# A change to a kernel

A Trainium2 kernel in Tile. Each change is traced through the code before it is run; then its result is given, and at the end why.

## The inputs

From the reference program:

~~~python
kernel_name = 'mk_macaron_d2_jaxref_r8_d865b0'
~~~

The reference program's inputs, by name, type and shape:

~~~text
L0_attn_x: float32 [8, 256, 128]
L0_attn_Wq: float32 [128, 128]
L0_attn_Wk: float32 [128, 128]
L0_attn_Wv: float32 [128, 128]
L0_attn_Wo: float32 [128, 128]
L0_attn_Wbeta: float32 [16, 128]
L0_attn_rms_weight: float32 [128]
L0_ffn_gate_w: float32 [8, 128]
L0_ffn_gate_b: float32 [8]
L0_ffn_w1: float32 [8, 128, 512]
L0_ffn_b1: float32 [8, 512]
L0_ffn_w2: float32 [8, 512, 128]
L0_ffn_b2: float32 [8, 128]
L1_attn_w_qkv: float32 [128, 384]
L1_attn_w_out: float32 [128, 128]
L1_attn_b_out: float32 [128]
L1_attn_gamma: float32 [128]
L1_attn_beta: float32 [128]
L1_ffn_Wg: float32 [128, 8]
L1_ffn_W1: float32 [8, 128, 256]
L1_ffn_W2: float32 [8, 256, 128]
~~~

## The kernel

This version passes the check below. Parts that the changes do not touch are left out, as marked.

~~~python
from contextlib import ExitStack
import concourse.bass as bass
import concourse.tile as tile
from concourse.ap import dram_disjoint_views
from concourse import mybir
from concourse.masks import make_identity
from concourse._compat import with_exitstack
F32 = mybir.dt.float32
I32 = mybir.dt.int32
BF16 = mybir.dt.bfloat16
AF = mybir.ActivationFunctionType
ALU = mybir.AluOpType
AX = mybir.AxisListType
# ... lines 14 to 19 stand in the diff
SL = P // B
NT = S // SL
TB = 4
NB = NT // TB
BW = TB * P
CT = TB * SL
F0, F1 = 512, 256
CHUNKS = [(0, 3), (3, 4), (7, 4), (11, 3), (14, 2)]
BANKS = {"h": 3, "y": 2, "m": 2, "f": 1, "gates": 1}
CAP = B * S // E
SORTED = NT // 2
EPS = 1e-5
QSCALE = 1.0 / HD**0.5
LAGS = {"pe": 0.5, "act": 0.3, "dve": 0.2, "pool": 0.2, "sp": 2.5}
class Weave:
    def __init__(self, load):
        self.table, self.load = None, load
        self.free = dict.fromkeys(("pe", "act", "dve", "pool", "sp"), 0.0)
        self.done = {}
        self.now = 0.0
        self.streams, self.at, self.nexts, self.ranks, self.rank = [], [], [], [], 0
    def also(self, engine, us, lag=0.2):
        self.free[engine] = max(self.now, self.free[engine]) + us
        return self.free[engine] + lag
    def mark(self, key, us=None):
        self.done[key] = self.now if us is None else us
    def spawn(self, stream, rank=None):
        self.ranks.append(self.rank if rank is None else rank)
        self.streams.append(stream)
        self.at.append(self.now)
        self.nexts.append(next(stream, None))
    def run(self, streams):
        for rank, s in streams:
            self.spawn(s, rank)
        streams, at, nexts = self.streams, self.at, self.nexts
        while any(n is not None for n in nexts):
            best = None
            for i, n in enumerate(nexts):
                if n is None:
                    continue
                if n[0] in self.free:
                    start = max(at[i], self.free[n[0]])
                elif n[0] == "until":
                    start = max(at[i], n[1])
                elif n in self.done:
                    start = max(at[i], self.done[n])
                else:
                    continue
                if best is None or (start, -self.ranks[i], at[i]) < best[:3]:
                    best = start, -self.ranks[i], at[i], i
# ... lines 70 to 83 left out
            at[i] = self.now = start
            nexts[i] = next(streams[i], None)
@with_exitstack
def kernel_body(ctx: ExitStack, tc: tile.TileContext, a: dict, out: bass.AP):
    nc = tc.nc
    act, dve, pe, pool = nc.scalar, nc.vector, nc.tensor, nc.gpsimd
    const = ctx.enter_context(tc.tile_pool(name="const", bufs=1))
    work = ctx.enter_context(tc.tile_pool(name="work", bufs=2))
    small = ctx.enter_context(tc.tile_pool(name="small", bufs=3))
    psum = {}
    x = const.tile([P, NT, D], F32, name="x")
# ... lines 95 to 103 left out
    ident = const.tile([P, P], F32, name="ident")
    make_identity(nc, ident)
# ... lines 106 to 112 left out
    for e in range(E):
        pool.memset(rev[:, e : e + 1], float(E - e))
    earlier = const.tile([P, P], F32, name="earlier")
    pool.affine_select(
        out=earlier, in_=ones, compare_op=ALU.is_gt, fill=0.0, base=0, pattern=[[1, P]],
        channel_multiplier=-1,
    )
    row = const.tile([P, 4], I32, name="row")
    pool.iota(row, pattern=[[0, 4]], base=0, channel_multiplier=1)
    col = const.tile([P, 4], I32, name="col")
    pool.iota(col, pattern=[[1, 4]], base=0, channel_multiplier=0)
    part = const.tile([P, 4], F32, name="part")
    x1 = const.tile([P, NT, D], F32, name="x1")
# ... lines 126 to 133 left out
    def slots_of(n, k=2):
        return (k * n * P + E * (P - 1)) // P
# ... lines 136 to 141 left out
    def woven(dram, moe, pools):
        scan_room = pools.enter_context(ExitStack())
        scan = scan_room.enter_context(tc.tile_pool(name="scan", bufs=2))
        weave = Weave(act.preload_act_table_set)
        also, mark = weave.also, weave.mark
# ... lines 147 to 150 left out
        def vec(n):
            return "dve", 0.07 + 0.00105 * n, 0.14
        tile_no = const.tile([P, slots_of(NT)], F32, name="tile_no")
        pool.iota(
            tile_no, pattern=[[1, slots_of(NT)]], base=0, channel_multiplier=0,
            allow_small_or_imprecise_dtypes=True,
        )
        before = const.tile([E, 2, E], F32, name="before")
        pool.memset(before, 1.0)
        pool.affine_select(
            out=before[:, 1, :], in_=before[:, 1, :], compare_op=ALU.is_ge, fill=0.0, base=0,
            pattern=[[1, E]], channel_multiplier=-1,
# ... lines 163 to 178 left out
        for sign, base in ((1, 0), (-1, HD - 1)):
            pool.affine_select(
                out=heads_of, in_=heads_of, compare_op=ALU.is_ge, fill=0.0, base=base,
                pattern=[[-sign * HD, NH]], channel_multiplier=sign,
# ... lines 183 to 187 left out
        pool.affine_select(
            out=sooner, in_=sooner, compare_op=ALU.is_gt, fill=0.0, base=0, pattern=[[1, E], [-1, E]],
            channel_multiplier=0,
# ... lines 191 to 205 left out
        sorted_tiles = {key: slots_of(sizes[key]) for key in calls if key in is_sorted}
# ... lines 207 to 221 left out
        def statistics(src, n, name, tag, bufs=1):
# ... lines 223 to 234 left out
        def layer_norm(dst, src, n, name, tag, bufs=1):
# ... lines 236 to 244 left out
        most = max(n for _, n in calls.values())
        def flat(shape, n, name, tag, dt, bufs, nt=None):
# ... lines 247 to 303 left out
        def transposed(src, m, name, tag):
            b = yield from acquire("m")
            yield "pe", 0.15 * m
            pt = bank("m", b, [P, TB, P], f"pt{name}")
# ... lines 308 to 314 left out
        def gates(key):
            t0, n = calls[key]
            name = "g" + "".join(map(str, key))
            xs = x[:, t0 : t0 + n]
            c = chosen[key] = {}
            def own(shape, tag, dt=F32):
                return flat(shape, n, f"{tag}{name}", tag, dt, 1)
            def kept(shape, tag):
# ... lines 323 to 354 left out
            for g in range(0, n, TB):
                m = min(TB, n - g)
                big = [
                    moe.tile([P, TB, E, E], F32, name=f"big{name}_{g}_{k}", tag=f"big{k}", bufs=1)[:, :m]
# ... lines 359 to 399 left out
        def turned_gates(key, g, m):
# ... lines 401 to 407 left out
            for i in range(m):
                pe.transpose(pg[:, i, :], gate[:, g + i, :], ident)
# ... lines 410 to 414 left out
        def biasing(key):
# ... lines 416 to 423 left out
            xs = x[:, t0 : t0 + m, :]
            yield vec(m * D)
            dve.tensor_tensor(xs, xs, pb[:, :m], ALU.add)
            mark(("free", "m", b))
            mark(("biased", key))
        def route(key, then=None):
            c = chosen[key]
            n = sizes[key]
            K = c["o"].shape[1]
            name = "r" + "".join(map(str, key))
            nt = slots_of(n, K)
            both = c["both"]
            def own(shape, tag, dt=F32):
                return flat(shape, n, f"{tag}{name}", tag, dt, 1, nt)
            def kept(shape, tag, dt=I32):
                return flat(shape, n, f"{tag}{name}", f"{tag}k", dt, 2, nt)
            b = yield from acquire("m")
            yield "pe", 0.15 * n
            pc = bank("m", b, [P, most + 2, E], f"pc{name}")
            counts = pc[:E, most, 0:1]
            for i in range(n):
                pe.matmul(counts, lhsT=both[:, i, :], rhs=ones[:, 0:1], start=i == 0, stop=i == n - 1)
            over = moe.tile([E, most], F32, name=f"over{name}", tag="over", bufs=1)[:, :n]
            yield vec(n)
            dve.scalar_tensor_tensor(
                over, tile_no[:E, :n], float(P), counts.to_broadcast([E, n]), ALU.mult, ALU.is_lt
            )
            tiles = moe.tile([E, 1], F32, name=f"tiles{name}", tag="tiles", bufs=1)
            yield vec(n)
            dve.tensor_reduce(tiles, over, AX.X, ALU.add)
            tb = moe.tile([E, P], F32, name=f"tb{name}", tag="tb", bufs=1)
            yield vec(P)
            dve.tensor_scalar(tb, ones[:E, :], tiles, None, ALU.mult)
            yield "pe", 0.2 * n + 0.2
            end = pc[:, most + 1, :]
# ... lines 459 to 467 left out
            sel = moe.tile([P, 2, most, E], F32, name=f"sel{name}", tag="sel", bufs=1)[:, :K, :n, :]
            yield vec(K * n * E)
            dve.tensor_tensor(
                sel, place.unsqueeze(1).to_broadcast([P, K, n, E]), c["o"], ALU.mult
            )
            slot = kept([P, 2 * n], "slot")[:, : K * n]
            yield vec(K * n * E)
            with nc.allow_low_precision("whole numbers below 4096"):
                dve.tensor_reduce(slot.rearrange("p (k n) -> p k n", k=K), sel, AX.X, ALU.add)
            past = own([P, nt, E], "past")
            yield vec(nt * E)
            dve.tensor_tensor(
                past, tile_no[:, :nt].unsqueeze(2).to_broadcast([P, nt, E]), bc_mid(end, nt), ALU.is_ge
            )
            mark(("free", "m", b))
            te = own([P, nt], "te")
            yield vec(nt * E)
            dve.tensor_reduce(te, past, AX.X, ALU.add)
            tei = kept([P, nt], "tei")
            yield vec(nt)
            dve.tensor_scalar(tei, te, float(E - 1), None, ALU.min)
            slots = [slot[:, k * n : (k + 1) * n] for k in range(K)]
            c.update(slots=slots, te=tei)
            mark(("expert", key))
            weave.spawn(scattering(key, slots))
            if then:
                yield from then
        def scattering(key, slots):
            c = chosen[key]
            n = sizes[key]
# ... lines 498 to 527 stand in the diff
        WB = 8
        W2 = moe.tile([P, E, F0], F32, name="W2", tag="W2", bufs=1)
        loaded = []
        released = [0]
        taken = [0]
        users = []
        def experts_of(key, t, engine):
            m = min(TB, sorted_tiles[key] - t)
            _, values = nc.values_load_multi_w_load_instructions(
                chosen[key]["te"][0:1, t : t + m], engines=[engine], min_val=0, max_val=E - 1,
# ... lines 538 to 540 left out
        def loading():
            for key in [*calls, *("f0", "f1")]:
                sort = key in sorted_tiles
                if sort:
                    yield "expert", key
                for t in range(sorted_tiles[key] if sort else E):
                    k = len(loaded)
                    if key in calls or t % 2 == 0:
# ... lines 549 to 551 left out
                        room = moe.tile([P, F0 + n_f], F32, name=f"w{k}", tag="w", bufs=WB)
                    users[-1] = k
                    yield "sp", 0.9 if sort and t % TB == 0 else 0.4, 0
                    w = room
                    if sort:
                        if t % TB == 0:
                            es = experts_of(key, t, mybir.EngineType.SP)
                        if key in calls:
                            src = a["w0"][bass.ds(es[t % TB], 1)]
                        else:
                            src = a["w1"][bass.ds(es[t % TB], 1), :, :F1]
# ... lines 563 to 567 left out
                    mark(("weights", k), weave.now + 3.0)
                    if key == ("in", 0):
                        yield "sp", 0.4, 0
                        sync.dma_start(out=W2[:, t, :], in_=a["w02"][t])
                        mark(("second", t), weave.now + 3.0)
# ... lines 573 to 581 left out
        def second(e, f):
            if isinstance(e, int):
                return W2[:, e, f * D : (f + 1) * D]
            return W2[:, bass.ds(e, 1), f * D : (f + 1) * D].rearrange("p e d -> p (e d)")
        def second1(e, f):
# ... lines 587 to 589 left out
            return l1["W"][:, bass.ds(e, 1), cols].rearrange("p e d -> p (e d)")
# ... lines 591 to 608 left out
        def dense(key):
# ... lines 610 to 614 left out
            for e in range(E + 1):
# ... lines 616 to 618 left out
                if before:
                    if key == ("in", 0):
                        yield "second", e - 1
                    yb = yield from acquire("y")
                    py = bank("y", yb, [P, TB, D], f"py{name}_{e}")
                for f in range(n_f):
                    mine = range(f * n // n_f, (f + 1) * n // n_f) if before else ()
                    if e < E:
                        k = yield from acquire("h")
                    if mine:
                        yield "free", "h", before[2]
                    yield "pe", (e < E) * 0.22 * n + 0.9 * len(mine), 0.05
                    if e < E:
# ... lines 632 to 636 left out
                        weave.spawn(emptying(k, 0.2 + 0.13 * n, relu))
                        hs.append(h)
                    for i in mine:
                        for g in range(n_f):
                            pe.matmul(
                                py[:, i, :], lhsT=before[0][g][:, i * P : (i + 1) * P],
                                rhs=second(e - 1, g), start=g == 0, stop=g == n_f - 1,
                            )
                if before:
                    release()
                    products[key, e - 1] = py, yb
                    mark(("product", key, e - 1), weave.now + 0.3)
                before = hs, w, k
            mark(("through", key))
        def adding(key):
# ... lines 652 to 654 left out
            for e in range(E):
                yield "product", key, e
                py, k = products.pop((key, e))
                for i in range(n):
                    yield "dve", 0.28, 0.0
                    xs = x[:, t0 + i, :]
                    dve.scalar_tensor_tensor(xs, py[:, i, :], gate[:, i, e : e + 1], xs, ALU.mult, ALU.add)
                mark(("free", "y", k))
            yield "biased", key
            mark(("x", key))
        sources, turn_no = {}, []
        XB = 3
        def fetching():
            k = 0
            for key, nt in sorted_tiles.items():
                yield "routed", key
                for t in range(0, nt, TB):
                    if k >= XB:
# ... lines 673 to 682 stand in the diff
                    k += 1
        def experts(key):
            name, nt = "p" + "".join(map(str, key)), sorted_tiles[key]
            n_f = (F0 if key in calls else F1) // P
            us = 0.22 * n_f
            ys = dram_of[key][1]
            pending = None
            turned = {}
            def turn(g):
                if g * TB < nt:
                    yield "fetched", key, g
                    k = yield from acquire("h")
                    yield "pe", 0.6, 0.05
# ... lines 696 to 704 stand in the diff
            def store(k, y, py, t, m):
                yield "act", 0.6
                act.copy(y[:, :m], py[:, :m])
                mark(("free", "y", k))
                yield "sp", 0.4, 3.5
                t0 = t - m + 1
                sync.dma_start(
                    out=ys[t0 * P : (t + 1) * P].rearrange("(q p) d -> p q d", p=P), in_=y[:, :m]
# ... lines 713 to 718 stand in the diff
                if t % TB == 0:
                    yb = yield from acquire("y")
                    sums[t // TB] = yb, bank("y", yb, [P, TB, D], f"py{name}_{t}")
                yb, py = sums[t // TB]
                yield "free", "h", k
                yield "pe", us, 0.05
                for g in range(n_f):
                    pe.matmul(
# ... lines 727 to 733 stand in the diff
            yield from turn(0)
            for t in range(nt):
                if t % TB == 2:
                    yield from turn(t // TB + 1)
                if t % TB == 0:
                    es = experts_of(key, t, mybir.EngineType.PE)
                w = yield from take()
                k = yield from acquire("h")
                xT, source = turned[t // TB]
# ... lines 743 to 753 left out
                if key in calls:
                    weave.spawn(emptying(k, 1.15, relu))
                else:
                    weave.spawn(emptying(k, 0.4, gelu, GELU))
# ... lines 758 to 761 left out
        YG = 10
        BY_VECTOR = ("in", 1), ("out", n_c - 3), ("out", n_c - 2)
        def combining(key, parts):
# ... lines 765 to 769 left out
            def joined(what, g, m):
# ... lines 771 to 775 left out
                xs = x[:, t0 + g : t0 + g + m, :]
                if key in BY_VECTOR:
# ... lines 778 to 782 left out
                    dve.tensor_tensor(xs, xs, pb[:, :m], ALU.add)
                    mark(("free", "m", b))
                    for j in range(2 * g, 2 * (g + m)):
                        i, k = divmod(j, 2)
                        yield "got", key, j
                        yield "dve", 0.3, 0.0
                        dve.scalar_tensor_tensor(
                            x[:, t0 + i, :], got.pop(j), c["p"][k][:, i : i + 1], x[:, t0 + i, :], ALU.mult,
                            ALU.add,
# ... lines 792 to 795 left out
                for i in range(m):
                    gates = moe.tile([P, 2, P], F32, name=f"dg{name}_{g}_{i}", tag="dg")
                    for k in range(2):
                        yield "act", 0.28
                        act.activation(
                            gates[:, k, :], ident, AF.Copy, scale=c["p"][k][:, g + i : g + i + 1]
# ... lines 802 to 805 left out
                    for k in range(2):
                        j = 2 * (g + i) + k
                        pe.matmul(
                            pb[:, i, :], lhsT=gates[:, k, :], rhs=got.pop(j), start=False,
# ... lines 810 to 814 left out
                dve.tensor_tensor(xs, xs, pb[:, :m], ALU.add)
                mark(("free", "m", b))
                mark(("x", what))
            def back():
                for part in parts:
                    yield from joined(*part)
            weave.spawn(back())
            for j in range(2 * n):
                if j >= YG:
                    yield "back", key, j - YG
                yield "pool", 1.27, 0
                y = moe.tile([P, D], F32, name=f"yg{name}_{j}", tag="yg", bufs=YG)
                i, k = divmod(j, 2)
                pool.indirect_dma_start(
                    out=y, out_offset=None, in_=dram_of[key][1],
                    in_offset=bass.IndirectOffsetOnAxis(ap=c["slots"][k][:, i : i + 1], axis=0),
# ... lines 831 to 840 left out
        def prepare(c):
# ... lines 842 to 844 left out
            xn = work.tile([P, TB, D], F32, name=f"xn{name}", tag="xn0", bufs=1)
            xs = x[:, t0 : t0 + n]
# ... lines 847 to 857 left out
            pt = bank("m", b, [P, TB, P], f"pt{name}")
# ... lines 859 to 867 left out
            def relayout(i, pp, m, f, free, t):
# ... lines 869 to 873 left out
                sp = scan.tile([m, BW], F32, name=f"sp{name}_{i}", tag=f"sp{i % 2 if i < 3 else i}", bufs=1)
                flat_sp = sp[:, :w]
                sp = flat_sp.rearrange("m (b t) -> m b t", b=B)
# ... lines 877 to 1077 left out
        def finish(c):
# ... lines 1079 to 1128 left out
            for i in range(n):
                yield "dve", 0.28, 0.0
                xs = x[:, t0 + i, :]
                dve.scalar_tensor_tensor(xs, pw[:, i, :], ri[:, i : i + 1], xs, ALU.mult, ALU.add)
            mark(("finished", c))
        def routing():
            for key in calls:
                if key == ("in", 1):
                    weave.spawn(centring(0, gwT))
# ... lines 1138 to 1144 left out
        def tensor():
            for key in calls:
                yield from experts(key) if key in is_sorted else dense(key)
# ... lines 1148 to 1151 left out
        def combines():
            for key in calls:
# ... lines 1154 to 1157 left out
                elif key in is_sorted:
                    yield from combining(key, [(key, 0, calls[key][1])])
        def moving():
            yield "until", 200.0
            yield "sp", 0.4, 5.0
            sync.dma_start(out=rows1, in_=a["rows1"])
            for c, (t0, n) in enumerate(CHUNKS):
                yield "x", ("out", c)
                for b in range(B):
                    yield "sp", 0.4, 0
# ... lines 1168 to 1171 left out
                for half in range(2):
                    if not t0 < (half + 1) * NT // 2 <= t0 + n:
                        continue
                    yield "sp", 0.4, 2.5
                    sync.dma_start(
                        out=x1.rearrange("p (b q) d -> p q b d", q=2)[:, half],
                        in_=xd[:, half * P : (half + 1) * P, :].rearrange("b s d -> s b d"),
                    )
                    mark(("x1", half), weave.now + 2.5)
        l1 = {}
        def opening():
# ... lines 1183 to 1187 left out
            for e in range(E):
                yield "sp", 0.4, 1.0
# ... lines 1190 to 1195 left out
            bits = one([P, 10, 7], "bits", dt=I32)
# ... lines 1197 to 1203 left out
        def one(shape, name, tag=None, bufs=1, dt=F32):
            return l1["room"].tile(shape, dt, name=name, tag=tag or name, bufs=bufs)
        GROUPS = {
            "f0": [[2 * b + q for b in range(b0, b0 + TB)] for q in range(2) for b0 in (0, TB)],
            "f1": [list(range(i, i + TB)) for i in range(0, NT, TB)],
        }
        FEW = {"f0": (1, 3), "f1": (2, 3)}
        ALL = {"f0": (0, 2), "f1": (0, 1)}
        def few_of(key):
            return [t for k in FEW[key] for t in GROUPS[key][k]]
        def tiles_of(t, g):
            return t[:, g[0] : g[-1] + 1 : g[1] - g[0]]
        def heads(key):
# ... lines 1217 to 1225 stand in the diff
                yield "head", key, k
            yield from choosing(key)
        def head(key, k, g):
            c = chosen[key]
            if key == "f0":
                yield "x1", k // 2
            else:
                yield "attended", g[0] // 2
                yield "attended", g[-1] // 2
            dense_too = k in ALL[key]
            src = tiles_of(x1, g)
            name = f"{key}{k}"
            if dense_too:
                xn = moe.tile([P, TB * D], F32, name=f"xn{name}", tag=f"xn{TB}", bufs=1)
                xn = xn.rearrange("p (n d) -> p n d", d=D)
                m = ALL[key].index(k)
                yield "through", (unsorted[-2:] if key == "f0" else [("f0", 0), ("f0", 2)])[m]
                yield from head_norm(xn, src, c, k, name)
                xT = c["xT"][k] = yield from transposed(xn, TB, name, "xTFalse")
# ... lines 1245 to 1247 left out
            else:
                m = FEW[key].index(k) * TB
                weave.spawn(head_norm(c["xn"][:, m : m + TB], src, c, k, name))
# ... lines 1251 to 1255 left out
                dve.tensor_tensor(tiles_of(c["lg"], g), pl, bc(c["rs", k], E), ALU.mult)
            mark(("free", "m", b))
            mark(("head", key, k))
        def head_norm(xn, src, c, k, name):
            mv = small.tile([P, TB, 2], F32, name=f"mv{name}", tag="mv4h")
            for i in range(TB):
                st = small.tile([P, 6], F32, name=f"st{name}_{i}", tag="st", bufs=4)
# ... lines 1263 to 1268 left out
            for i in range(TB):
                yield vec(D)
                dve.tensor_scalar(
                    xn[:, i, :], src[:, i, :], mv[:, i, 0:1], rs[:, i : i + 1], ALU.subtract, ALU.mult
                )
            mark(("xn", name))
        def choosing(key):
            c = chosen[key]
            after = dict(took="ex", sc="sd", fe="may", fr="ex")
            def own(shape, tag, dt=F32):
                return one(shape, f"{tag}{key}", f"c{after.get(tag, tag)}", dt=dt)
            yield ("masks",)
            p = yield from softmax(c["lg"], NT, own)
            bits, all_ones = l1["bits"], l1["ones"]
            thr = small.tile([P, E], F32, name=f"thr{key}", tag="thr")
            yield vec(E)
            dve.memset(thr, 0.0)
            half = NT // 2
            def many(t, k):
                return t.unsqueeze(2).to_broadcast([P, k, half, E])
            for rnd in range(10):
                cand = small.tile([P, 7, E], F32, name=f"cand{key}_{rnd}", tag="cand")
                yield vec(7 * E)
                dve.tensor_tensor(
                    cand.bitcast(I32), bc(bits[:, rnd], E), bc_mid(thr.bitcast(I32), 7), ALU.bitwise_or
# ... lines 1294 to 1297 left out
                ge = ge[:, : 7 * NT * E].rearrange("p (k n e) -> p k n e", k=7, n=NT)
                def sums(h, pc=pc, ge=ge, rnd=rnd):
                    yield "pe", 0.3, 0.25
                    for t in range(h * half, (h + 1) * half):
                        pe.matmul(pc, lhsT=all_ones, rhs=ge[:, :, t], start=t == 0, stop=t == NT - 1)
                    mark(("counted", key, rnd, h))
                for h in range(2):
                    tiles = slice(h * half, (h + 1) * half)
                    yield "dve", 0.54, 0.0
                    dve.tensor_tensor(
                        ge[:, :, tiles], p[:, tiles].unsqueeze(1).to_broadcast([P, 7, half, E]),
# ... lines 1309 to 1312 left out
                    weave.spawn(sums(h))
                ok = small.tile([P, 8, E], F32, name=f"ok{key}_{rnd}", tag="ok")
# ... lines 1315 to 1318 left out
                dve.scalar_tensor_tensor(ok[:, :7], pc, CAP - 0.5, cand, ALU.is_ge, ALU.mult)
                mark(("free", "m", b))
                thr = small.tile([P, E], F32, name=f"thr{key}_{rnd}", tag="thr")
                yield vec(8 * E)
                dve.tensor_reduce(thr, ok.rearrange("p k e -> p e k"), AX.X, ALU.max)
            gt, eq = (own([P, NT, E], tag, BF16) for tag in ("gt", "eq"))
            for t, op in ((eq, ALU.is_equal), (gt, ALU.is_gt)):
                yield vec(P)
                dve.tensor_tensor(t, p, bc_mid(thr, NT), op)
            b = yield from acquire("m")
            yield "pe", 2.6, 0.25
            pk = bank("m", b, [P, NT, E], f"pk{key}")
            for t in range(NT):
                pe.matmul(pk, lhsT=all_ones, rhs=bc_mid(gt[:, t], NT), start=t == 0, stop=False)
            for t in range(1, NT):
                pe.matmul(
                    pk[:, t:], lhsT=all_ones, rhs=eq[:, : NT - t], start=False, stop=False,
# ... lines 1336 to 1338 left out
            took = own([P, NT, E], "took")
            yield vec(P)
            dve.scalar_tensor_tensor(took, pk, CAP - 0.5, eq, ALU.is_lt, ALU.mult)
            mark(("free", "m", b))
            yield vec(P)
            dve.tensor_tensor(took, took, gt, ALU.add)
            any_ = own([P, NT], "any")
            yield vec(P)
            dve.tensor_reduce(any_, took, AX.X, ALU.max)
            free = own([P, NT], "free")
            yield vec(NT)
            dve.tensor_scalar(free, any_, -1.0, 1.0, ALU.mult, ALU.add)
            may = own([P, NT, E], "may")
            yield vec(P)
            dve.tensor_tensor(may, took, bc(free, E), ALU.max)
            pm = own([P, NT, E], "pm")
            yield vec(P)
            dve.tensor_tensor(pm, may, p, ALU.mult)
            sc = own([P, NT, E], "sc")
            yield vec(P)
            dve.scalar_tensor_tensor(sc, may, 1.0, pm, ALU.subtract, ALU.add)
            oh = own([P, NT, E], "oh")
            yield from first_largest(sc, NT, own([P, NT], "fm"), oh, own)
            o = own([P, SORTED, E], "few")
            for m in range(2):
                yield vec(TB * E)
                dve.tensor_copy(
                    o[:, m * TB : (m + 1) * TB, :], tiles_of(oh, GROUPS[key][FEW[key][m]])
                )
            c.update(both=o, o=o.unsqueeze(1))
            for k in FEW[key]:
                yield "xn", f"{key}{k}"
            mark(("normalized", key))
            yield from route(key)
            gate = own([P, NT, E], "gate")
            yield vec(P)
# ... lines 1375 to 1381 stand in the diff
                    mine[:, m * TB : (m + 1) * TB], tiles_of(gate, GROUPS[key][FEW[key][m]]), AX.X, ALU.add
                )
            c["mine"] = mine
            mark(("mine", key))
        def everyone(key):
            n_f = F1 // P
            before = None
            yield ("through", unsorted[-1]) if key == "f0" else ("weights of", 4 * B - 1)
            c = chosen[key]
            order = [(k, e) for k in ALL[key] for e in range(E)]
            for n, (k, e) in enumerate(order + [(None, None)]):
                hs = []
                if e == 0:
                    yield "head", key, k
                if before:
                    yb = yield from acquire("y")
                    py = bank("y", yb, [P, TB, D], f"py{key}_{n}")
                for f in range(n_f):
                    if k is not None:
                        hb = yield from acquire("h")
                        yield "pe", 1.0, 0.2
                        ph = bank("h", hb, [P, BW], f"ph{key}_{n}_{f}")
                        pe.matmul(
                            ph, lhsT=l1["W"][:, e, f * P : (f + 1) * P], rhs=c["xT"][k], start=True,
                            stop=True,
                        )
                        h = hidden(f"h{key}_{n}_{f}")
                        def gelu(h=h, ph=ph):
                            act.activation(h, ph, AF.Gelu)
                        weave.spawn(emptying(hb, 0.6, gelu, GELU))
                        hs.append((h, hb))
                    if before:
                        for i in range(f * TB // n_f, (f + 1) * TB // n_f):
                            for b in before[1]:
                                yield "free", "h", b
                            yield "pe", 0.5, 0.2
                            for ff in range(n_f):
                                pe.matmul(
                                    py[:, i, :], lhsT=before[0][ff][:, i * P : (i + 1) * P],
                                    rhs=second1(before[3], ff), start=ff == 0, stop=ff == n_f - 1,
                                )
                if before:
                    weave.spawn(settling(key, py, yb, before[2], before[3], n), 3 if ("gate", key) in weave.done else None)
                if e == E - 1:
                    mark(("through", (key, k)))
                before = [h for h, _ in hs], [b for _, b in hs], k, e
        SHARED = 12
        added = {}
        kept = dict.fromkeys(("f0", "f1"), 0)
        def settling(key, py, yb, k, e, n):
            c = chosen[key]
            src = py
            waits = ("gate", key) not in weave.done
            if waits:
                i = kept[key]
                kept[key] += 1
                if key == "f1" and i >= E:
                    yield "weighed", 4 * B - 1
# ... lines 1440 to 1444 left out
                act.copy(src, py)
                mark(("free", "y", yb))
            yield "gate", key
            for i, t in enumerate(GROUPS[key][k]):
                yield "dve", 0.28, 0.0
                dve.scalar_tensor_tensor(
                    x1[:, t, :], src[:, i, :], c["gate"][:, t, e : e + 1], x1[:, t, :], ALU.mult, ALU.add
                )
            if not waits:
                mark(("free", "y", yb))
# ... lines 1455 to 1458 left out
        def returning(key):
            yield "computed", key
            yield "mine", key
            c = chosen[key]
            tiles = few_of(key)
            got = {}
            def back():
                for j, t in enumerate(tiles):
                    yield "got", key, j
                    yield "dve", 0.35, 0.0
                    dve.scalar_tensor_tensor(
                        x1[:, t, :], got.pop(j), c["mine"][:, j : j + 1], x1[:, t, :], ALU.mult, ALU.add
                    )
                    mark(("moved", key, t))
            weave.spawn(back())
            for j in range(len(tiles)):
                yield "pool", 1.27, 0
                y = moe.tile([P, D], F32, name=f"yg{key}_{j}", tag="yg", bufs=YG)
                pool.indirect_dma_start(
                    out=y, out_offset=None, in_=dram_of[key][1],
                    in_offset=bass.IndirectOffsetOnAxis(ap=c["slots"][0][:, j : j + 1], axis=0),
                )
# ... lines 1481 to 1492 stand in the diff
        s_no = [0]
        made, vs, relued = {}, [], {}
        def s_bank(shape, name):
            return (yield from s_banks([(shape, name)]))[0]
        def s_banks(wanted):
            got = []
            for _ in wanted:
                tag = SCORE_BANKS[s_no[0] % len(SCORE_BANKS)]
                s_no[0] += 1
                got.append((tag, claim(tag)))
# ... lines 1503 to 1505 left out
            return [
                (bank(tag, k, shape, name), ("free", tag, k)) for (tag, k), (shape, name) in zip(got, wanted)
            ]
        def projecting():
# ... lines 1510 to 1518 left out
            for b in range(B):
                for t in (2 * b, 2 * b + 1):
                    yield "moved", "f0", t
# ... lines 1522 to 1526 left out
        def project(b):
            xn = one([P, 2, D], f"xna{b}", "xna", 2)
            yield from layer_norm(xn, x1[:, 2 * b : 2 * b + 2], 2, f"a{b}", "a")
            pt, free = yield from s_bank([P, 2, P], f"pta{b}")
            yield "pe", 0.35, 0.2
            for i in range(2):
                pe.transpose(pt[:, i, :], xn[:, i, :], ident)
            yield "act", 0.37, 0.15
            xT = one([P, S], f"xTa{b}", "xTa", 2)
            act.copy(xT, pt.rearrange("p a b -> p (a b)"))
# ... lines 1537 to 1539 left out
            pool.tensor_tensor(xb, xn, bc_mid(b_out, 2), ALU.add)
            pq, free = yield from s_bank([P, 2, S], f"pq{b}")
# ... lines 1542 to 1544 left out
            k = one([P, 4, S], f"k{b}", "k", 2)
            q = one([P, S], f"q{b}", "q", 2)
            for j in range(4):
                if j % 2:
                    yield "act", 0.4, 0.15
                    act.activation(k[:, j, :], pq[:, 1], AF.Copy, scale=part[:, j : j + 1])
                else:
                    yield vec(300)
                    dve.tensor_scalar(k[:, j, :], pq[:, 1], part[:, j : j + 1], None, ALU.mult)
# ... lines 1554 to 1569 left out
        def scoring():
            for n in range(4 * B):
                b, j = divmod(n, 4)
                if j == 0:
                    yield "projected", b
                if n == 0:
                    for t in GROUPS["f0"][ALL["f0"][1]]:
                        yield "moved", "f0", t
# ... lines 1578 to 1580 left out
                pss = yield from s_banks([([P, 2, S], f"ps{b}_{j}_{g}") for g in range(4)])
                yield "pe", 1.05, 0.2
                for kc in range(2):
                    for g in range(4):
                        rows = slice(32 * g, 32 * g + 32)
                        pe.matmul(
                            pss[g][0][:, kc, :], lhsT=k[rows, j, kc * P : (kc + 1) * P],
                            rhs=q[rows, :], start=True, stop=True,
                        )
                ws = [one([P, 2, S], f"w{b}_{j}_{g}", "w", SHARED) for g in range(4)]
                relued[n] = ws
                left = [4]
                for g in range(4):
                    weave.spawn(relu_of(n, g, *pss[g], ws[g], left))
        def relu_of(n, g, ps, free, w, left):
# ... lines 1596 to 1601 left out
            mark(free, weave.now - 0.6)
# ... lines 1603 to 1605 left out
        def weighing():
            for n in range(4 * B):
                b, j = divmod(n, 4)
                yield "weights of", n
                v = made[b][2]
                ws = relued.pop(n)
                if j == 0:
                    if b > 1:
                        yield "summed", "b", b - 2
                    sums = x[:, b % 2 * (NT // 2) : (b % 2 + 1) * (NT // 2), :].rearrange(
                        "p (j s) d -> p j (s d)", j=4
                    )
                if j % 2 == 0:
                    yb = yield from acquire("y")
                    pa = bank("y", yb, [P, 2, S], f"pa{b}_{j}")
# ... lines 1621 to 1629 left out
                if j % 2:
                    weave.spawn(summing(b, j, pa, yb, sums))
        def summing(b, j, pa, yb, sums):
            yield "act", 0.58, 0.15
            act.copy(sums[:, j - 1 : j + 1, :], pa)
            mark(("free", "y", yb))
            if j == 3:
                weave.spawn(attended(b, sums), 3)
        def attended(b, sums):
            xb = made[b][3]
            on = one([P, 2, NH, HD], f"on{b}", "on", 2)
            for qc in range(2):
                pq, free = yield from s_bank([P, 4, 4, 32], f"pqa{b}_{qc}")
                yield "pe", 0.55, 0.2
                for j in range(4):
                    pe.transpose(
                        pq[:, j].rearrange("p g i -> p (g i)"), sums[:, j, qc * P : (qc + 1) * P], ident
# ... lines 1647 to 1649 left out
                den = small.tile([P, 4, 4], F32, name=f"den{b}_{qc}", tag="den")
                yield vec(16)
                dve.tensor_scalar(den, pq[:, :, :, HD], 1e-6, None, ALU.add)
                rd = small.tile([P, 4, 4], F32, name=f"rd{b}_{qc}", tag="rd")
# ... lines 1654 to 1656 left out
                dve.tensor_tensor(
                    on[:, qc].rearrange("p (g j) d -> p j g d", j=4), pq[:, :, :, :HD], bc(rd, HD), ALU.mult
# ... lines 1659 to 1662 left out
            for qc in range(2):
                pe.transpose(po[:, qc, :], on[:, qc].rearrange("p h d -> p (h d)"), ident)
# ... lines 1665 to 1674 left out
            dve.tensor_tensor(y, pw, xb, ALU.add)
# ... lines 1676 to 1678 left out
            xs = x1[:, 2 * b : 2 * b + 2, :]
            yield "pool", 0.73
            pool.tensor_tensor(z, z, bc_mid(gamma, 2), ALU.mult)
            yield "pool", 0.73
            pool.tensor_tensor(z, z, bc_mid(beta, 2), ALU.add)
            yield "pool", 0.73
            pool.tensor_tensor(xs, xs, z, ALU.add)
            mark(("attended", b))
        weave.run(
            [
                (1, loading()), (1, fetching()), (1, routing()), (1, tensor()), (2, adds()), (2, combines()),
# ... lines 1690 to 1696 stand in the diff
    with tc.tile_pool(name="psum", bufs=2, space=PSUM) as psum["pool"], tc.tile_pool(
        name="dram", bufs=2, space=DRAM
    ) as dram, tc.tile_pool(name="moe", bufs=2) as moe, ExitStack() as pools, tc.manual_schedule(
        engines=engines
    ):
        woven(dram, moe, pools)
def _layout(inputs):
    import numpy as np
    g = {k: np.asarray(v) for k, v in inputs.items()}
    qkv = g["L1_attn_w_qkv"].reshape(D, NH, 3, HD)
    w0 = np.concatenate(
        [g["L0_ffn_w1"], g["L0_ffn_b1"].reshape(E, F0 // P, P).transpose(0, 2, 1)], axis=2
    )
    w1 = np.concatenate(
# ... lines 1711 to 1714 left out
        axis=2,
    )
    def wide(v):
        return np.broadcast_to(v, (P, v.shape[-1]))
    arrays = {
        "x": g["L0_attn_x"].reshape(B, NT, SL, D).transpose(0, 2, 1, 3).reshape(P, NT, D),
        "few": np.concatenate([g["L0_ffn_gate_w"].T, wide(g["L0_ffn_gate_b"])], axis=1),
        "w0": w0,
        "w02": g["L0_ffn_w2"].reshape(E, F0 // P, P, D).transpose(0, 2, 1, 3).reshape(E, P, F0),
        "rows0": np.concatenate(
            [g[f"L0_attn_W{k}"].T for k in "qkvo"]
            + [np.concatenate([g["L0_ffn_b2"], np.zeros((P - E, D), np.float32)])]
            + [g["L0_attn_Wbeta"].T, g["L0_attn_rms_weight"].reshape(D, 1)],
            axis=1,
        ),
        "rows1": np.concatenate(
# ... lines 1731 to 1734 left out
            axis=1,
# ... lines 1736 to 1739 left out
def kernel(**inputs):
# ... lines 1741 to 1744 left out
    for name, v in _layout(inputs).items():
        arrays[f"in_{name}_dram"] = v
        args[name] = nc.dram_tensor(
            f"in_{name}_dram", v.shape, mybir.dt.from_np(v.dtype), kind="ExternalInput"
        ).ap()
    out = nc.dram_tensor("out_0_dram", (B, S, D), F32, kind="ExternalOutput").ap()
# ... lines 1751 to 1754 left out
~~~

## The check

Each version is built for the chip and then run in the instruction-level simulator with its race detector on. The run must end, and the outputs must be finite and agree with the reference within bounds. A version can fail by a data race, a semaphore race, a deadlock, NaN or inf, wrong values, a read of memory that it has not written, or a refusal by the build. The simulator fills memory that was never written with NaN and refuses most reads of bytes that still belong to an earlier tile. Tile gives a tile its slot at its first write; tiles of one tag take their slots in the order in which the code first writes them, while other ready work may be reordered; a deadlock over slots is found when the kernel is built. The race detector takes semaphore waits and drains, with what follows from them, as order. Queue order serves between TensorE's matmuls and transposes, except in the row-tile case below; on another engine it does not order a compute instruction's write after an earlier compute instruction's read, whatever the distance. It also counts as data races, when nothing orders them, two engines on one PSUM bank and 32-partition quadrant, reads included; two matmuls from different row tiles of one tiling mode into one bank and quadrant; and two Pool instructions in which different Q7 cores both read or both write the same 16 partitions, the cores being counted from each operand's start partition. A wait on an engine's compute instruction covers its earlier compute instructions. Most reads of SBUF or PSUM bytes last written under another tensor's name are refused, padding included.

## Change 1, to the kernel above

~~~diff
--- before.py
+++ after.py
@@ -14,6 +14,7 @@
 PSUM = bass.MemoryType.PSUM
 DRAM = bass.MemoryType.DRAM
 P = 128
+DX = P + 2
 B, S, D = 8, 256, 128
 NH, HD = 16, 8
 E = 8
@@ -498,30 +499,59 @@
             yield "clear", places[key]
             yield "normalized", key
             views = dram_disjoint_views(dram_of[key][0], len(slots) * n)
+            if key == "f1":
+                yield "mine", key
             for i in range(n):
                 for k in range(len(slots)):
                     yield "pool", 1.3, 0
                     pool.indirect_dma_start(
                         out=views.pop(),
                         out_offset=bass.IndirectOffsetOnAxis(ap=slots[k][:, i : i + 1], axis=0),
-                        in_=c["xn"][:, i, :], in_offset=None,
+                        in_=(c["rows"] if "rows" in c else c["xn"])[:, i, :], in_offset=None,
                     )
             mark(("routed", key), weave.now + 4.0)
+            if key == "f1":
+                views = dram_disjoint_views(dram_of[key][1], n)
+                for i in range(n):
+                    yield "pool", 1.0, 0
+                    pool.indirect_dma_start(
+                        out=views.pop(),
+                        out_offset=bass.IndirectOffsetOnAxis(ap=slots[0][:, i : i + 1], axis=0),
+                        in_=x1[:, few_of(key)[i], :], in_offset=None,
+                    )
+                mark(("kept rows", key), weave.now + 3.0)
+                weave.spawn(keeping(key))
+        residuals = {}
+        delivered = dram_disjoint_views(out.rearrange("b s d -> (b s) d"), slots_of(SORTED, 1) + B)
+        def keeping(key):
+            yield "kept rows", key
+            for t in range(sorted_tiles[key]):
+                if t >= YG:
+                    yield "delivered", t - YG
+                yield "sp", 0.4, 0
+                y = moe.tile([P, D], F32, name=f"yg{key}_{t}", tag="yg", bufs=YG)
+                sync.dma_start(out=y, in_=dram_of[key][1][t * P : (t + 1) * P])
+                residuals[t] = y
+                mark(("residual", t), weave.now + 2.5)
         def dram_rows(i, nt):
-            rows = [
-                nc.dram_tensor(f"rows_{i}_{k}", [nt * P, D], F32, kind="Internal").ap() for k in range(2)
+            return [
+                nc.dram_tensor(f"rows_{i}_{k}", [nt * P, D if k or i < 3 else DX], F32, kind="Internal").ap()
+                for k in range(2)
             ]
-            return rows
         def clearing():
             for k, ((rows, _), us) in enumerate(zip(buffers, (15.0, 45.0, 300.0, 340.0))):
                 yield "until", us
-                n = rows.shape[0] // P
-                for r in range(0, n, (NT + E) // 2):
-                    m = min(n - r, (NT + E) // 2)
-                    yield "sp", 0.4, 2.0
-                    sync.dma_start(
-                        out=rows[r * P : (r + m) * P].rearrange("(p w) d -> p w d", p=P), in_=x1[:, :m, :]
-                    )
+                zeros = x1[:, : (NT + E) // 2, :].rearrange("p n d -> p (n d)")
+                for part in (rows,) if k < 3 else buffers[k]:
+                    n, w = part.shape[0] // P, part.shape[1]
+                    most_rows = zeros.shape[1] // w
+                    for r in range(0, n, most_rows):
+                        m = min(n - r, most_rows)
+                        yield "sp", 0.4, 2.0
+                        sync.dma_start(
+                            out=part[r * P : (r + m) * P].rearrange("(p w) d -> p (w d)", p=P),
+                            in_=zeros[:, : m * w],
+                        )
                 mark(("clear", k))
         buffers = [dram_rows(i, nt) for i, nt in enumerate(rooms)]
         dram_of = {key: buffers[i] for key, i in places.items()}
@@ -673,10 +703,12 @@
                         yield "turned", k - XB
                     yield "sp", 0.4, 0
                     m = min(TB, nt - t)
-                    xs = moe.tile([P, TB, D], F32, name=f"xs{k}", tag="xs", bufs=XB)
+                    rows = dram_of[key][0]
+                    w = rows.shape[1]
+                    xs = moe.tile([P, TB * DX], F32, name=f"xs{k}", tag="xs", bufs=XB)[:, : TB * w]
+                    xs = xs.rearrange("p (q d) -> p q d", d=w)
                     sync.dma_start(
-                        out=xs[:, :m],
-                        in_=dram_of[key][0][t * P : (t + m) * P].rearrange("(q p) d -> p q d", p=P),
+                        out=xs[:, :m], in_=rows[t * P : (t + m) * P].rearrange("(q p) d -> p q d", p=P)
                     )
                     sources[key, t // TB] = xs, m
                     mark(("fetched", key, t // TB), weave.now + 4.5)
@@ -696,9 +728,12 @@
                     xs, m = sources.pop((key, g))
                     pt = bank("h", k, [P, TB, P], f"pt{name}_{g}")
                     for i in range(m):
-                        pe.transpose(pt[:, i, :], xs[:, i, :], ident)
-                    mark(("turned", len(turn_no)))
+                        pe.transpose(pt[:, i, :], xs[:, i, :D], ident)
+                    if key != "f1":
+                        mark(("turned", len(turn_no)))
                     turn_no.append(g)
+                    if key == "f1":
+                        weave.spawn(targets(g, xs, m), 3)
                     xT = moe.tile([P, TB, P], F32, name=f"xT{name}_{g}", tag="xsT", bufs=2)
                     weave.spawn(emptying(k, 0.6, lambda: act.copy(xT[:, :m], pt[:, :m])))
                     turned[g] = xT, k
@@ -713,6 +748,31 @@
                 )
                 if t == nt - 1:
                     mark(("computed", key))
+            targeted = {}
+            def targets(g, xs, m):
+                yield vec(TB)
+                at = small.tile([P, TB], I32, name=f"at{g}", tag="at", bufs=8)[:, :m]
+                dve.tensor_scalar(at, xs[:, :m, D + 1], -1.0, float(B * S), ALU.mult, ALU.add)
+                yield vec(TB)
+                by = small.tile([P, TB], F32, name=f"by{g}", tag="by", bufs=8)[:, :m]
+                dve.tensor_copy(by, xs[:, :m, D])
+                mark(("turned", len(turn_no) - 1))
+                targeted[g] = at, by
+            def deliver(k, py, t):
+                g, i = divmod(t, TB)
+                yield "residual", t
+                at, by = targeted[g]
+                y = residuals.pop(t)
+                yield "dve", 0.3, 0.15
+                dve.scalar_tensor_tensor(y, py[:, i, :], by[:, i : i + 1], y, ALU.mult, ALU.add)
+                if i == TB - 1 or t == nt - 1:
+                    mark(("free", "y", k))
+                yield "pool", 1.0, 0
+                pool.indirect_dma_start(
+                    out=delivered.pop(), out_offset=bass.IndirectOffsetOnAxis(ap=at[:, i : i + 1], axis=0),
+                    in_=y, in_offset=None, bounds_check=B * S - 1, oob_is_err=False,
+                )
+                mark(("delivered", t))
             sums = {}
             of = second if key in calls else second1
             def second_of(t, e, h, k):
@@ -727,7 +787,9 @@
                         py[:, t % TB, :], lhsT=h[:, g, :], rhs=of(e, g), start=g == 0, stop=g == n_f - 1
                     )
                 release()
-                if t % TB == TB - 1 or t == nt - 1:
+                if key == "f1":
+                    weave.spawn(deliver(yb, py, t), 3)
+                elif t % TB == TB - 1 or t == nt - 1:
                     m = t % TB + 1
                     y = moe.tile([P, TB, D], F32, name=f"y{name}_{t}", tag="y")
                     weave.spawn(store(yb, y, py, t, m))
@@ -1217,9 +1279,18 @@
             yield "room", "layer1"
             c = chosen[key] = dict(xT={})
             c["lg"] = one([P, NT, E], f"lg{key}", "lg")
-            c["xn"] = moe.tile([P, most * D], F32, name=f"xn{key}", tag=f"xn{most}", bufs=1)[
-                :, : SORTED * D
-            ].rearrange("p (n d) -> p n d", d=D)
+            w = DX if key == "f1" else D
+            c["rows"] = moe.tile([P, most * D], F32, name=f"xn{key}", tag=f"xn{most}", bufs=1)[
+                :, : SORTED * w
+            ].rearrange("p (n d) -> p n d", d=w)
+            c["xn"] = c["rows"][:, :, :D]
+            if key == "f1":
+                yield "pool", 0.3
+                pool.iota(
+                    c["rows"][:, :, D + 1], pattern=[[-P, len(few_of(key))]],
+                    base=B * S - P * few_of(key)[0], channel_multiplier=-1,
+                    allow_small_or_imprecise_dtypes=True,
+                )
             for k, g in enumerate(GROUPS[key]):
                 weave.spawn(head(key, k, g))
             for k in range(NB):
@@ -1375,7 +1446,7 @@
             dve.scalar_tensor_tensor(gate, oh, 0.5, p, ALU.mult, ALU.mult)
             c["gate"] = gate
             mark(("gate", key))
-            mine = own([P, SORTED], "mine")
+            mine = c["rows"][:, :, D] if key == "f1" else own([P, SORTED], "mine")
             for m in range(2):
                 yield vec(TB * E)
                 dve.tensor_reduce(
@@ -1481,12 +1552,13 @@
                 got[j] = y
                 mark(("got", key, j), weave.now + 3.0)
         def storing():
-            for b in range(B):
+            for b in range(few_of("f1")[0] // 2):
                 yield "moved", "f1", 2 * b
                 yield "moved", "f1", 2 * b + 1
                 yield "sp", 0.4
                 sync.dma_start(
-                    out=out[b].rearrange("(q s) d -> s q d", s=P), in_=x1[:, 2 * b : 2 * b + 2, :]
+                    out=delivered.pop(0).rearrange("(b q s) d -> b s q d", q=2, s=P)[b],
+                    in_=x1[:, 2 * b : 2 * b + 2, :],
                 )
         H1 = HD + 1
         SCORE_BANKS = ["h", "m", "h", "f", "h", "m"]
@@ -1690,7 +1762,7 @@
                 (0, scanning()), (3, preparing()), (2, constants()), (2, finishing()), (2, moving()), (1, clearing()),
                 (1, opening()), (3, heads("f0")), (-1, everyone("f0")), (1, experts("f0")), (2, returning("f0")),
                 (3, projecting()), (1, scoring()), (2, weighing()),
-                (3, heads("f1")), (-1, everyone("f1")), (1, experts("f1")), (2, returning("f1")), (1, storing()),
+                (3, heads("f1")), (-1, everyone("f1")), (1, experts("f1")), (1, storing()),
             ]
         )
     engines = {getattr(mybir.EngineType, e) for e in ("PE", "Activation", "DVE", "Pool", "SP")}
~~~

### Trace

1. Hunks in order.
 - `DX = P + 2` = 130.
 - `scattering`: f1 waits for `"mine"`, scatters 130-wide rows, then scatters x1 tiles into `dram_of[key][1]` and spawns `keeping`, which uses tag "yg" with `YG` slots.
 - `dram_rows`: the first buffer of room 3 becomes 130 wide.
 - `clearing`: flat zero source; room 3 has both buffers cleared.
 - `fetching`: tag "xs" grows to `TB * DX` floats.
 - `turn`: transposes `xs[:, i, :D]`, and f1 spawns `targets` (tags "at", "by", 8 buffers).
 - `deliver`: DVE on a "y" bank, then a bounded Pool scatter into `out`.
 - `second_of`: f1 spawns `deliver` instead of `store`.
 - `heads`: tag `xn{most}` is viewed as rows of 128 or 130; f1 adds a Pool `iota` into column D + 1.
 - `choosing`: "mine" for f1 becomes column D of the rows.
 - `storing`: four batches only; `returning("f1")` is removed.

2. Tile and view counts. `GROUPS["f1"]` is [0..3], [4..7], [8..11], [12..15]; `FEW["f1"]` = (2, 3), so `few_of("f1")` = 8..15. `slots_of(8, 1)` = (1024 + 1016) // 128 = 15. `delivered` has 15 + 8 = 23 views; `storing` pops 4 (b = 0..3, tiles 0..7) and `deliver` pops 15, total 19. No view runs out.

3. Target arithmetic. The iota base is 2048 − 128·8 = 1024, with steps of −128 per tile and −1 per partition. Tile 8, p = 0 gives 1024, so `at` = 2048 − 1024 = 1024, the row of `out` for tile 8. Tile 15, p = 127 gives 1024 − 896 − 127 = 1, so `at` = 2047. A zero padding row gives 2048, above `B*S - 1`, and is skipped. The mapping is right provided padding holds zeros.

4. Clearing. `zeros` has 12·128 = 1536 columns. With w = 130, `most_rows` = 11; for 15 rows of tiles the trips are r = 0, m = 11 (1430 columns) and r = 11, m = 4 (520 columns). Both fit. The source is x1 before `moving` fills it; the initialising lines of x1 are left out, so whether it is still zero around 340 µs in the plan cannot be read here.

5. Who writes the 130 columns before the scatter? Columns 0..127 come from `head_norm`, column 128 from the reduce into `mine`, and column 129 from the iota. `scattering` waits on `"normalized"` and `"mine"`, so all three are emitted before the scatter. For f0, `w` = D and `c["rows"]` equals `c["xn"]`. No unwritten column is read.

6. Room in the tag. 8·130 = 1040 floats must fit `most * D`. `most` comes from `calls`, whose lines are left out. `dense` puts at most TB = 4 tiles in a call's bank, and "in" covers what remains; 12 would give 1536. A value of at least 9 is needed; the printed lines do not settle it.

7. Does the new iota alter the order of first writes on tag `xn{most}`, which has `bufs=1`? `heads("f0")` and `heads("f1")` are both started by `weave.run`, and both begin with `yield "room", "layer1"`. That key is not per layer half, so both streams wake at the same planned time. In the old text `heads` only called `moe.tile(...)`, which takes no slot; the first write came in `head_norm`, which for f1 sits behind `yield "attended", ...` and so came long after f0's use.

8. Now the first trip after the room opens.
 - `heads("f0")` creates the tile xnf0 with no write and spawns heads. Heads k = 1 and k = 3 are in FEW; each yields `"x1", k // 2` and then spawns `head_norm`.
 - `heads("f1")` creates xnf1, yields `"pool", 0.3`, and emits `pool.iota(c["rows"][:, :, D + 1], ...)`. Nothing before that line names f0, `"attended"` or `"x1"`.
 So xnf1 is written with only the room as its gate.

9. Could f0 still write first? Its earliest write to xnf0 is the `dve.tensor_scalar(xn[:, i, :], ...)` loop in `head_norm`, which follows four statistics tiles, their aggregation and the reciprocal deviation. Those go through DVE steps of about 0.2 µs for each 128-wide call, and the `"x1"` mark must also have come. The Pool entry starts at `max(at, free["pool"])`; the Pool costs printed are at most about 1.3 µs, and rank 3 wins ties. The four 128-wide statistics steps take about 0.8 µs if the omitted lines charge `vec(D)`, with aggregation and the root after them. The iota is planned first, clearly so if x1 is not yet in.

10. What follows from xnf1 holding the only slot? Its accessors are the iota, the f1 `head_norm` writes, the f1 `mine` reduces and the f1 row scatter. The slot is released only after the last of these. xnf0's first write has to wait for that release.

11. Is the wait circular? The f1 norms read x1 tiles 8..15 after `"attended"`; that needs `"moved", "f0", t`, which comes from `returning("f0")`, which gathers rows computed by `experts("f0")` from rows scattered out of xnf0. So f1's scatter depends on xnf0 being written, and xnf0's write depends on f1's scatter. On DVE alone, xnf0's writes stand ahead of f1's in emission order, so the later ones can never run. The cycle closes on every schedule with this order of first writes.

12. Other places, briefly. `targets` marks `"turned"` after both DVE reads of the xs columns, and "at"/"by" have 8 buffers for four groups. `deliver` frees the "y" bank after the last tile of each group, and its DVE operation has only `py` in PSUM. `keeping` takes "yg" slots after `"delivered", t - YG`, so ten slots cover fifteen tiles. `storing` covers tiles 0..7, and `deliver` covers 8..15 from x1 rows kept in DRAM. None of these fails ahead of step 11.

13. Weighing. The doubts on zero padding and on `most` rest on unprinted lines. The reversed first write on the one-slot tag follows from printed lines and is met while the kernel is being built. The forecast is a slot deadlock between xnf0 and xnf1. The residual doubt is whether the unseen opening of the room is late enough for f0's norm to get in first, which both heads' shared gate argues against.

Verdict before the run: it deadlocks (chance of passing: 8 in 100).

### Result

The version deadlocked.

~~~text
DeadlockException: Deadlock detected!
Tile xnf0_7560 (needed by I-8086, InstTensorScalarPtr from kernel.py::1342) is waiting for a slot of tag 'xn9' of pool 'moe' (bufs=1); all of that tag's slots are held by xnf1_7563.
Tile pbout4_8116 (needed by I-8117, InstMatmult from kernel.py::423) is waiting for a slot of tag 'm1' of pool 'psum' (bufs=1); all of that tag's slots are held by plf01_8088.
If the tiles on a line above must be live at the same time, raise bufs= for their tag or give some of them another tag.
  line 1823, in kernel: with tile.TileContext(nc) as tc:
~~~

## Trying a fix

Steps 7 to 11 already found this fault: the early `pool.iota` gives the only slot of tag 'xn9' to xnf1_7563, so xnf0_7560 waits at I-8086. The pbout4_8116 wait on plf01_8088 likely follows. The iota belongs in `scattering`, after `"mine"`, where the f1 rows already exist.

~~~diff
--- before.py
+++ after.py
@@ -502,4 +502,10 @@
             if key == "f1":
                 yield "mine", key
+                yield "pool", 0.3
+                pool.iota(
+                    c["rows"][:, :, D + 1], pattern=[[-P, len(few_of(key))]],
+                    base=B * S - P * few_of(key)[0], channel_multiplier=-1,
+                    allow_small_or_imprecise_dtypes=True,
+                )
             for i in range(n):
                 for k in range(len(slots)):
@@ -1285,11 +1291,4 @@
             ].rearrange("p (n d) -> p n d", d=w)
             c["xn"] = c["rows"][:, :, :D]
-            if key == "f1":
-                yield "pool", 0.3
-                pool.iota(
-                    c["rows"][:, :, D + 1], pattern=[[-P, len(few_of(key))]],
-                    base=B * S - P * few_of(key)[0], channel_multiplier=-1,
-                    allow_small_or_imprecise_dtypes=True,
-                )
             for k, g in enumerate(GROUPS[key]):
                 weave.spawn(head(key, k, g))
~~~

The first write of xnf1 is again a `head_norm` write behind `"attended"`, after the f0 scatter has been emitted, so the slot passes from xnf0 to xnf1. The iota still precedes every f1 scatter on Pool. The tag name xn9 gives 1152 floats against 1040 needed. The remaining risk is zero padding: x1 must still be zero when room 3 is cleared, or stray rows land in `out`. Other hidden faults in delivery are less likely. Chance of passing: 72 in 100.

The patched version passed the check.

The pass confirms that moving the `pool.iota` out of `heads` cures the fault; the patched version was not run on a chip. Every part of the change is kept. The iota now stands between `"mine"` and the f1 scatters. Another place to mend is `targets`, whose mark reads `len(turn_no) - 1` late; no run shown changes that line. That the padding is zero rests on left-out lines of x1; the pass supports it in the simulator only.

## Why change 1 failed

The rule that decides the case is the slot assignment stated under the check: a tile takes its slot at its first write, and tiles of one tag are first written in the order in which the code writes them. With `bufs=1`, the later tile's first write waits for the last use of the earlier one. Before the change the first write to the f1 rows was f1's `head_norm`, behind `yield "attended", ...`, which kept it after f0's use.

On a chip. The build stops while the instructions are being ordered, so no program exists and nothing reaches a chip.

The trace in hindsight. The forecast was right, and steps 7 to 11 decided it.

Step 6 left `most` open; the tag's name in the message gives 9, which is the smallest value that holds the 130-wide rows. Step 9 rested partly on left-out costs, and the message confirms its order.

Step 12 is right that `targets` marks `"turned"` after both DVE reads of the xs columns, but it leaves out the index of the mark. `len(turn_no) - 1` is evaluated late, so if another turn came between, it would name the later group. The patched version keeps that line and passes, so the simulator's run did not suffer from it. The doubt of step 4 about zeros in x1 is not settled by the deadlock; the pass of the patched version supports the zeros in the simulator.

To carry over. When a change makes the first write to a tile come earlier, and its tag has fewer slots than tiles, compare its gate with the first write of the tag's other tiles, and check whether releasing the new holder depends on them.
